# A change to a kernel

A Trainium2 kernel in Tile. Each change is traced through the code before it is run; then its result is given, and at the end why.

## The inputs

From the reference program:

~~~python
kernel_name = 'mk_sandwich_d1_jaxref_r2_320b6b'
_drawn_inputs = setup_inputs
def setup_inputs(seed: int=0):
    np.random.seed(seed)
    _w = jnp.asarray
    def _L0_attn_setup():
        import jax, jax.numpy as jnp
        import numpy as np
        D_MODEL = 512
        NUM_HEADS = 16
        HEAD_DIM = D_MODEL // NUM_HEADS
        ALPHA = 1.0
        key = jax.random.key(seed)
        ks = jax.random.split(key, 9)
        B, T, D = (2, 1024, D_MODEL)
        s = 1.0 / np.sqrt(D)
        inp = {'x': jax.random.normal(ks[0], (B, T, D), dtype=jnp.float32), 'Wq': jax.random.uniform(ks[1], (D, D), jnp.float32, -s, s), 'bq': jax.random.uniform(ks[2], (D,), jnp.float32, -s, s), 'Wk': jax.random.uniform(ks[3], (D, D), jnp.float32, -s, s), 'bk': jax.random.uniform(ks[4], (D,), jnp.float32, -s, s), 'Wv': jax.random.uniform(ks[5], (D, D), jnp.float32, -s, s), 'bv': jax.random.uniform(ks[6], (D,), jnp.float32, -s, s), 'Wo': jax.random.uniform(ks[7], (D, D), jnp.float32, -s, s), 'bo': jax.random.uniform(ks[8], (D,), jnp.float32, -s, s)}
        return inp
    _L0_attn_in = _L0_attn_setup()
    def _L0_ffn_setup():
        import jax, jax.numpy as jnp
        import numpy as np
        IN_FEATURES = 512
        ACT_BITS = 4
        def _hadamard(size: int) -> np.ndarray:
            h = np.array([[1.0]], dtype=np.float64)
            while h.shape[0] < size:
                h = np.block([[h, h], [h, -h]])
            return (h / np.sqrt(size)).astype(np.float32)
        def _quantize_activations(x, bits=ACT_BITS):
            pos = 2 ** (bits - 1) - 1
            neg = 2 ** (bits - 1)
            scale = jnp.clip(jnp.max(jnp.abs(jax.lax.stop_gradient(x)), axis=-1, keepdims=True), 1e-05) / pos
            q = jnp.clip(jnp.round(x / scale), -neg, pos) * scale
            return x + jax.lax.stop_gradient(q - x)
        def _ternary_quantize_ste(w):
            scale = jnp.clip(jnp.mean(jnp.abs(jax.lax.stop_gradient(w)), axis=1, keepdims=True), 1e-05)
            n = w / scale
            tern = jnp.where(n > 0.5, 1.0, jnp.where(n < -0.5, -1.0, 0.0))
            q = tern * scale
            return w + jax.lax.stop_gradient(q - w)
        key = jax.random.key(seed)
        k1, k2 = jax.random.split(key)
        x = jax.random.normal(k1, (8, 4096, IN_FEATURES), dtype=jnp.float32)
        bound = 1.0 / np.sqrt(IN_FEATURES)
        weight = jax.random.uniform(k2, (512, IN_FEATURES), dtype=jnp.float32, minval=-bound, maxval=bound)
        return {'x': x, 'weight': weight}
    _L0_ffn_in = _L0_ffn_setup()
    _d = {'L0_attn_x': _L0_attn_in['x'], 'L0_attn_Wq': _L0_attn_in['Wq'], 'L0_attn_bq': _L0_attn_in['bq'], 'L0_attn_Wk': _L0_attn_in['Wk'], 'L0_attn_bk': _L0_attn_in['bk'], 'L0_attn_Wv': _L0_attn_in['Wv'], 'L0_attn_bv': _L0_attn_in['bv'], 'L0_attn_Wo': _L0_attn_in['Wo'], 'L0_attn_bo': _L0_attn_in['bo'], 'L0_ffn_weight': _L0_ffn_in['weight']}
    _x0 = _d['L0_attn_x']
    _d['L0_attn_x'] = jax.random.normal(jax.random.fold_in(jax.random.key(seed), 1), (8, 1024, 512), dtype=_x0.dtype)
    del _x0
    return _d
def setup_inputs(seed=0):
    import zlib
    import numpy as np
    out = dict(_drawn_inputs(seed))
    spreads = {}
    factors = {}
    for name, (base, spread) in spreads.items():
        noise = np.random.default_rng([zlib.crc32(name.encode()), seed]).standard_normal(out[name].shape)
        drawn = base * np.exp(spread * noise) if base else spread * noise
        out[name] = jnp.asarray(drawn.astype(out[name].dtype))
    for name, factor in factors.items():
        out[name] = (out[name] * factor).astype(out[name].dtype)
    return out
~~~

## The kernel

This version passes the check below.

~~~python
import math
from contextlib import ExitStack
import concourse.bass as bass
import concourse.tile as tile
from concourse import mybir
from concourse.masks import make_identity
from concourse._compat import with_exitstack
F32 = mybir.dt.float32
BF16 = mybir.dt.bfloat16
I32 = mybir.dt.int32
AF = mybir.ActivationFunctionType
ALU = mybir.AluOpType
AX = mybir.AxisListType
P = 128
B, T, D = 8, 1024, 512
H, HD = 16, 32
KD = D // P
CT = 512
NCHUNK = T // CT
TPC = CT // P
HPG = P // HD
NG = H // HPG
EPS = 1e-5
SCALE_MIN = 1e-5
QPOS = 7.0
MASKED = -3.0e38
ROUND = 12582912.0
ROOT_HD = math.sqrt(HD)
SLACK = 1.01
BAND_LIMIT = 12.5
NORM, REST = 3, 12
@with_exitstack
def sandwich_kernel(
    ctx: ExitStack,
    tc: tile.TileContext,
    x: bass.AP,
    wqT: bass.AP,
    bq: bass.AP,
    wkT: bass.AP,
    bk: bass.AP,
    wvT: bass.AP,
    bv: bass.AP,
    woT: bass.AP,
    bo: bass.AP,
    wf: bass.AP,
    had: bass.AP,
    out: bass.AP,
):
    nc = tc.nc
    PSUM = bass.MemoryType.PSUM
    xf = x.rearrange("b t d -> (b t) d")
    of = out.rearrange("b t d -> (b t) d")
    const = ctx.enter_context(tc.tile_pool(name="const", bufs=1))
    ident = const.tile([P, P], F32, name="ident")
    make_identity(nc, ident)
    ident_bf = const.tile([P, P], BF16, name="ident_bf")
    nc.vector.tensor_copy(ident_bf, ident)
    neghalf = const.tile([P, TPC], F32, name="neghalf")
    nc.gpsimd.memset(neghalf, -0.5)
    round_col = const.tile([P, 1], F32, name="round_col")
    nc.gpsimd.memset(round_col, ROUND)
    half1 = const.tile([P, 1], F32, name="half1")
    nc.gpsimd.memset(half1, 0.5)
    ones = const.tile([P, P], F32, name="ones")
    nc.gpsimd.memset(ones, 1.0)
    decay_cols = const.tile([P, 2, 2], F32, name="decay_cols")
    for own in range(2):
        for h in range(2):
            nc.gpsimd.iota(
                decay_cols[:, own, h : h + 1],
                pattern=[[0, 1]],
                base=-(P // 4 + h * P // 2 + (0 if own else P)),
                channel_multiplier=1,
                allow_small_or_imprecise_dtypes=True,
            )
    nc.gpsimd.memset(decay_cols[P // 2 :, 1, 0:1], MASKED)
    head_rows = const.tile([P, HD], BF16, name="head_rows")
    nc.gpsimd.memset(head_rows, 0.0)
    for hh in range(HPG):
        nc.gpsimd.memset(head_rows[hh * HD : (hh + 1) * HD, hh * 8 : (hh + 1) * 8], 1.0)
    bq_sb = const.tile([P, KD], F32, name="bq_sb")
    bk_sb = const.tile([P, KD], F32, name="bk_sb")
    bvT_sb = const.tile([P, KD], F32, name="bvT_sb")
    had_sb = const.tile([P, P], F32, name="had_sb")
    had0_sb = const.tile([P, P], F32, name="had0_sb")
    bqk_step = const.tile([P, 2, 2], F32, name="bqk_step")
    bo2 = const.tile([P, D], F32, name="bo2")
    allmax = const.tile([P, 1], F32, name="allmax")
    nc.gpsimd.memset(allmax, 0.0)
    ternT = const.tile([P, KD, D], BF16, name="ternT")
    wscale_row = const.tile([P, D], F32, name="wscale_row")
    def rstd_of(small, var, n, name):
        r = small.tile([P, n], F32, tag=f"rstd{n}", name=name)
        nc.gpsimd.tensor_scalar(r, var, EPS, None, ALU.add)
        nc.gpsimd.tensor_tensor(r, r, neghalf[:, :n], ALU.pow)
        return r
    def stats(small, src, name):
        st = small.tile([P, 6], F32, tag="st", name=f"st_{name}")
        mv = small.tile([P, 2], F32, tag="mv", name=f"mv_{name}")
        nc.vector.bn_stats(st, src)
        nc.vector.bn_aggr(mv, st)
        return mv
    def norm_in(pools, row0, xnT, t, name):
        xc = pools.row.tile([P, D], F32, tag="xc", name=f"xc_{name}", bufs=2)
        nc.sync.dma_start(xc, xf[row0, :])
        yield
        mv = stats(pools.small, xc, f"n_{name}")
        r = rstd_of(pools.small, mv[:, 1:2], 1, f"rstd_n_{name}")
        xn = pools.row.tile([P, D], F32, tag="xn", name=f"xn_{name}", bufs=1)
        nmr = pools.small.tile([P, 1], F32, tag="nmr", name=f"nmr_{name}")
        nc.gpsimd.tensor_scalar(nmr, mv[:, 0:1], r, -1.0, ALU.mult, ALU.mult)
        nc.scalar.activation(xn, xc, AF.Identity, bias=nmr, scale=r)
        yield
        pt = pools.ps_m.tile([P, KD, P], F32, tag="pm", name=f"xnT_ps_{name}")
        for k in range(KD):
            nc.tensor.transpose(pt[:, k, :], xn[:, k * P : (k + 1) * P], ident)
        nc.scalar.copy(xnT[:, :, t * P : (t + 1) * P], pt)
        yield
    def project(pools, name, lhs, rhs):
        ps = pools.ps_m.tile([P, D], F32, tag="pm", name=f"{name}_ps")
        for k in range(KD):
            nc.tensor.matmul(ps, lhs(k), rhs(k), start=(k == 0), stop=(k == KD - 1))
        return ps
    def project_qk(pools, which, w, bias_sb, dst, xnT, o, n):
        osl = slice(o * P, (o + 1) * P)
        ps = project(pools, f"{which}_{n}_{o}", lambda k: w[:, k, osl], lambda k: xnT[:, k, :])
        nc.scalar.activation(dst[:, o, :], ps, AF.Identity, bias=bias_sb[:, o : o + 1])
    def project_v(pools, w, v, xnT, t, n):
        tsl = slice(t * P, (t + 1) * P)
        ps = project(pools, f"v_{n}_{t}", lambda k: xnT[:, k, tsl], lambda k: w[:, k, :])
        nc.scalar.copy(v[:, t, :], ps)
    def rest(pools, n, row0, oT):
        row, small = pools.row, pools.small
        xr = row.tile([P, D], F32, tag="xr", name=f"xr_{n}", bufs=2)
        nc.sync.dma_start(xr, xf[row0, :])
        yield
        ps = project(pools, f"o_{n}", oT, lambda k: wo_sb[:, k, :])
        yield
        y = row.tile([P, D], F32, tag="y", name=f"y_{n}", bufs=1)
        nc.vector.tensor_tensor(y, ps, bo2, ALU.add)
        mva = stats(small, y, f"a_{n}")
        ra = rstd_of(small, mva[:, 1:2], 1, f"rstd_a_{n}")
        ca = small.tile([P, 1], F32, tag="ca", name=f"ca_{n}")
        nc.gpsimd.tensor_scalar(ca, mva[:, 0:1], ra, -1.0, ALU.mult, ALU.mult)
        yield
        x1 = row.tile([P, D], F32, tag="x1", name=f"x1_{n}", bufs=3)
        nc.vector.scalar_tensor_tensor(x1, y, ra, xr, ALU.mult, ALU.add)
        half = D // 2
        u = row.tile([P, D], F32, tag="u", name=f"u_{n}", bufs=1)
        nc.vector.tensor_tensor(u[:, :half], x1[:, :half], x1[:, half:], ALU.add)
        nc.vector.tensor_tensor(u[:, half:], x1[:, :half], x1[:, half:], ALU.subtract)
        u4 = u.rearrange("p (a b c) -> p a b c", a=2, b=2)
        w = row.tile([P, 2, 2, P], F32, tag="w", name=f"w_{n}", bufs=1)
        nc.vector.tensor_tensor(w[:, :, 0, :], u4[:, :, 0, :], u4[:, :, 1, :], ALU.add)
        nc.vector.tensor_tensor(w[:, :, 1, :], u4[:, :, 0, :], u4[:, :, 1, :], ALU.subtract)
        yield
        pt = pools.ps_m.tile([P, KD, P], F32, tag="pm", name=f"wT_ps_{n}")
        for k in range(KD):
            nc.tensor.transpose(pt[:, k, :], w[:, k // 2, k % 2, :], ident)
        wT = row.tile([P, KD, P], F32, tag="wT", name=f"wT_{n}", bufs=1)
        nc.scalar.copy(wT, pt)
        yield
        xh = pools.ps_m.tile([P, D], F32, tag="pm", name=f"h_{n}_ps")
        for k in range(KD):
            nc.tensor.matmul(
                xh[:, k * P : (k + 1) * P],
                wT[:, k, :],
                had_sb if k else had0_sb,
                start=True,
                stop=True,
            )
        sq = row.tile([P, D], BF16, tag="xh2", name=f"xh2_{n}", bufs=1)
        var = small.tile([P, 1], F32, tag="var", name=f"var_{n}")
        nc.scalar.activation(sq, xh, AF.Square, accum_out=var)
        rb = small.tile([P, 1], F32, tag="rstd1", name=f"rstd_b_{n}")
        nc.gpsimd.tensor_scalar(rb, var, 1.0 / D, EPS, ALU.mult, ALU.add)
        nc.gpsimd.tensor_tensor(rb, rb, neghalf[:, :1], ALU.pow)
        yield
        sc = small.tile([P, 1], F32, tag="sc", name=f"sc_{n}")
        nc.vector.tensor_reduce(sc, xh, AX.X, ALU.max, apply_absolute_value=True)
        nc.vector.tensor_scalar(sc, sc, rb, SCALE_MIN, ALU.mult, ALU.max)
        isc = small.tile([P, 1], F32, tag="isc", name=f"isc_{n}")
        nc.vector.reciprocal(isc, sc)
        nc.vector.tensor_scalar(isc, isc, rb, QPOS, ALU.mult, ALU.mult)
        yield
        qf = row.tile([P, D], F32, tag="qf", name=f"qf_{n}", bufs=1)
        nc.scalar.activation(qf, xh, AF.Identity, bias=round_col, scale=isc)
        qi = row.tile([P, D], BF16, tag="qi", name=f"qi_{n}", bufs=1)
        nc.vector.tensor_scalar(qi, qf, ROUND, QPOS, ALU.subtract, ALU.min)
        yield
        pq = pools.ps_m.tile([P, KD, P], BF16, tag="pm", name=f"qiT_ps_{n}")
        for k in range(KD):
            nc.tensor.transpose(pq[:, k, :], qi[:, k * P : (k + 1) * P], ident_bf)
        qiT = row.tile([P, KD, P], BF16, tag="qiT", name=f"qiT_{n}", bufs=1)
        nc.scalar.copy(qiT, pq)
        yield
        acc = project(pools, f"f_{n}", lambda k: qiT[:, k, :], lambda k: ternT[:, k, :])
        yield
        y2 = row.tile([P, D], F32, tag="y2", name=f"y2_{n}", bufs=1)
        nc.vector.scalar_tensor_tensor(y2, acc, sc, wscale_row, ALU.mult, ALU.mult)
        mvc = stats(small, y2, f"c_{n}")
        rc = rstd_of(small, mvc[:, 1:2], 1, f"rstd_c_{n}")
        cc = small.tile([P, 1], F32, tag="cc", name=f"cc_{n}")
        nc.gpsimd.tensor_scalar(cc, mvc[:, 0:1], rc, -1.0, ALU.mult, ALU.mult)
        nc.gpsimd.tensor_tensor(cc, cc, ca, ALU.add)
        yield
        nc.scalar.activation(y2, y2, AF.Identity, bias=cc, scale=rc)
        nc.gpsimd.tensor_tensor(y2, y2, x1, ALU.add)
        nc.sync.dma_start(of[row0, :], y2)
        yield
    class Pools:
        pass
    def band():
        es = ExitStack()
        pools = Pools()
        pools.row = es.enter_context(tc.tile_pool(name="row", bufs=2))
        pools.small = es.enter_context(tc.tile_pool(name="small", bufs=4))
        big = es.enter_context(tc.tile_pool(name="big", bufs=2))
        wts = es.enter_context(tc.tile_pool(name="wts", bufs=1))
        pools.ps_m = es.enter_context(tc.tile_pool(name="ps_m", bufs=3, space=PSUM))
        ps_s = es.enter_context(tc.tile_pool(name="ps_s", bufs=1, space=PSUM))
        ps_a = es.enter_context(tc.tile_pool(name="ps_a", bufs=1, space=PSUM))
        small, row = pools.small, pools.row
        class Chunk:
            def __init__(self, at):
                self.at = at
                self.b, self.c = divmod(at, NCHUNK)
                self.n = f"{self.b}_{self.c}"
                self.rests = []
        def norm_tile(ch, t):
            if t == 0:
                ch.xnT = big.tile([P, KD, CT], F32, tag="xnT", name=f"xnT_{ch.n}")
            r0 = ch.b * T + ch.c * CT + t * P
            return norm_in(pools, slice(r0, r0 + P), ch.xnT, t, f"{ch.n}_{t}")
        def norms(ch, which, srcs):
            ps = pools.ps_m.tile([P, CT], F32, tag="pm", name=f"n{which}_{ch.n}")
            for g, sq in enumerate(srcs):
                nc.tensor.matmul(
                    ps[g * HD : (g + 1) * HD, :], head_rows, sq, start=True, stop=True
                )
            m = small.tile([P, 1], F32, tag=f"m{which}", name=f"m{which}_{ch.n}")
            nc.vector.tensor_reduce(m, ps, AX.X, ALU.max)
            return m
        def squares(ch, which, src):
            sq = row.tile([P, KD, CT], BF16, tag="sq", name=f"sq{which}_{ch.n}", bufs=1)
            for o in range(0, KD, 2):
                nc.scalar.activation(sq[:, o : o + 2, :], src[:, o : o + 2, :], AF.Square)
            return [sq[:, o, :] for o in range(KD)]
        HB = 2
        HW = HB * P
        class Weight:
            def __init__(self, w, name):
                self.w, self.name = w, name
                self.a11, self.a12 = w[:, :HB, :HW], w[:, HB:, :HW]
                self.a21, self.a22 = w[:, :HB, HW:], w[:, HB:, HW:]
            def combine(self, engine):
                made = []
                for i in (1, 2, 4):
                    made.append(wts.tile([P, HB, HW], F32, name=f"{self.name}_s{i}"))
                s1, s2, s4 = made
                engine.tensor_tensor(s1, self.a21, self.a22, ALU.add)
                engine.tensor_tensor(s2, s1, self.a11, ALU.subtract)
                engine.tensor_tensor(s4, self.a12, s2, ALU.subtract)
                engine.tensor_tensor(self.a21, self.a11, self.a21, ALU.subtract)
                engine.tensor_scalar(self.a22, self.a22, -1.0, None, ALU.mult)
                self.parts = {
                    1: self.a11, 2: self.a12, 3: s4, 4: self.a22, 5: s1, 6: s2, 7: self.a21,
                }
        class Projections:
            ORDER = (1, 2, 6, 7, 5, 4, 3)
            def __init__(self, ch, before):
                self.ch, self.before, self.done = ch, before, 0
                ch.qT = big.tile([P, KD, CT], F32, tag="qT", name=f"qT_{ch.n}")
                ch.kT = big.tile([P, KD, CT], F32, tag="kT", name=f"kT_{ch.n}")
                ch.v = big.tile([P, TPC, D], F32, tag="v", name=f"v_{ch.n}")
            def combine(self, which):
                x = self.ch.xnT
                b11, b12 = x[:, :HB, :HW], x[:, :HB, HW:]
                b21, b22 = x[:, HB:, :HW], x[:, HB:, HW:]
                if which == 0:
                    t = big.tile([P, KD, HB, HW], F32, tag="T", name=f"T_{self.ch.n}", bufs=1)
                    self.t = t
                    nc.gpsimd.tensor_tensor(t[:, 0], b12, b11, ALU.subtract)
                    nc.gpsimd.tensor_tensor(t[:, 1], b22, t[:, 0], ALU.subtract)
                    self.parts = {1: b11, 2: b21, 3: b22, 5: t[:, 0], 6: t[:, 1]}
                else:
                    t = self.t
                    nc.gpsimd.tensor_tensor(t[:, 2], b22, b12, ALU.subtract)
                    nc.gpsimd.tensor_tensor(t[:, 3], t[:, 1], b21, ALU.subtract)
                    self.parts.update({7: t[:, 2], 4: t[:, 3]})
            def product(self):
                ch = self.ch
                kind, at = divmod(self.done, len(self.ORDER))
                self.done += 1
                which = self.ORDER[at]
                name = f"{'qkv'[kind]}{which}_{ch.n}"
                w, x = weights[kind].parts[which], self.parts[which]
                ps = pools.ps_m.tile([P, HB, HW], F32, tag="pm", name=f"{name}_ps")
                for o in range(HB):
                    osl = slice(o * P, (o + 1) * P)
                    for i in range(HB):
                        a, b = (x, w) if kind == 2 else (w, x)
                        nc.tensor.matmul(
                            ps[:, o, :], a[:, i, osl], b[:, i, :], start=(i == 0), stop=(i == HB - 1)
                        )
                dst = (ch.qT, ch.kT, ch.v)[kind]
                lo, hi = slice(0, HB), slice(HB, KD)
                left, right = slice(0, HW), slice(HW, 2 * HW)
                c11, c22 = dst[:, lo, left], dst[:, hi, right]
                c12, c21 = dst[:, lo, right], dst[:, hi, left]
                if kind == 2:
                    c12, c21 = c21, c12
                if which == 1:
                    self.u = row.tile([P, HB, HW], F32, tag="u2", name=f"u2_{name}", bufs=2)
                    if kind == 2:
                        nc.scalar.copy(self.u, ps)
                    else:
                        for o in range(HB):
                            nc.scalar.activation(
                                self.u[:, o, :],
                                ps[:, o, :],
                                AF.Identity,
                                bias=(bq_sb, bk_sb)[kind][:, o : o + 1],
                            )
                elif which == 2:
                    nc.vector.tensor_tensor(c11, ps, self.u, ALU.add)
                elif which == 6:
                    nc.vector.tensor_tensor(self.u, ps, self.u, ALU.add)
                elif which == 7:
                    self.u3 = row.tile([P, HB, HW], F32, tag="u3", name=f"u3_{name}", bufs=1)
                    if kind == 2:
                        nc.vector.tensor_tensor(self.u3, ps, self.u, ALU.add)
                    else:
                        for o in range(HB):
                            nc.vector.scalar_tensor_tensor(
                                self.u3[:, o, :],
                                ps[:, o, :],
                                bqk_step[:, kind, o : o + 1],
                                self.u[:, o, :],
                                ALU.add,
                                ALU.add,
                            )
                elif which == 5:
                    nc.vector.tensor_tensor(c22, ps, self.u3, ALU.add)
                    nc.vector.tensor_tensor(self.u, ps, self.u, ALU.add)
                elif which == 4:
                    nc.vector.tensor_tensor(c21, ps, self.u3, ALU.add)
                else:
                    nc.vector.tensor_tensor(c12, ps, self.u, ALU.add)
            def square(self):
                ch = self.ch
                self.sq = squares(ch, "k", ch.kT) if self.done >= 14 else squares(ch, "q", ch.qT)
            def bound(self):
                ch, before = self.ch, self.before
                if self.done < 14:
                    ch.mq = norms(ch, "q", self.sq)
                    return
                ch.mk = norms(ch, "k", self.sq)
                self.multiply()
            def multiply(self):
                ch, before = self.ch, self.before
                if ch.c:
                    mk = small.tile([P, 1], F32, tag="mkb", name=f"mkb_{ch.n}")
                    nc.vector.tensor_tensor(mk, ch.mk, before.mk, ALU.max)
                    mb = small.tile([P, 1], F32, tag="mb", name=f"mb_{ch.n}")
                    nc.vector.tensor_tensor(mb, ch.mq, before.mq, ALU.max)
                    nc.vector.tensor_tensor(mb, mb, mk, ALU.mult)
                    nc.vector.tensor_tensor(allmax, allmax, mb, ALU.max)
                else:
                    mk = ch.mk
                m2 = small.tile([P, 1], F32, tag="m2", name=f"m2_{ch.n}")
                nc.vector.tensor_tensor(m2, ch.mq, mk, ALU.mult)
                self.diag = diagonal(m2, ch.n)
            def shift(self):
                ch = self.ch
                shift = small.tile([P, 1], F32, tag="shift", name=f"shift_{ch.n}")
                nc.gpsimd.tensor_tensor(shift, spread_max(self.diag, ch.n), half1, ALU.pow)
                nc.gpsimd.tensor_scalar(shift, shift, -SLACK, -0.5, ALU.mult, ALU.add)
                nc.gpsimd.tensor_scalar(shift, shift, ROUND, None, ALU.add)
                nc.gpsimd.tensor_scalar(shift, shift, ROUND, None, ALU.subtract)
                ch.bias = small.tile([P, 2, 2], F32, tag="bias", name=f"bias_{ch.n}")
                nc.gpsimd.tensor_scalar(ch.bias, decay_cols, shift, None, ALU.add)
        def diagonal(col, n):
            diag = row.tile([P, P], F32, tag="diag", name=f"diag_{n}", bufs=1)
            nc.vector.tensor_scalar(diag, ident, col, None, ALU.mult)
            return diag
        def spread_max(diag, n):
            ps = pools.ps_m.tile([P, P], F32, tag="pm", name=f"m_ps_{n}")
            nc.tensor.matmul(ps, ones, diag, start=True, stop=True)
            m = small.tile([P, 1], F32, tag="spread", name=f"spread_{n}")
            nc.vector.tensor_reduce(m, ps, AX.X, ALU.max)
            return m
        class Unit:
            def __init__(self, ch, before, u):
                self.ch, self.before = ch, before
                self.half, self.g = divmod(u, NG)
                self.oT = ch.oT[self.half]
                self.n = f"{ch.n}_{self.half}_{self.g}"
                self.first = ch.c == 0 and self.half == 0
            def keys(self, which):
                m = 2 * self.half + which
                return (self.before, TPC - 1) if m < 0 else (self.ch, m)
            PARTS = ((0, 0, 2 * P, P), (-1, 0, P, 0), (1, P, P, 3 * P))
            def parts(self):
                return [p for p in self.PARTS if not (self.first and p[0] < 0)]
            def scores(self):
                ch, g = self.ch, self.g
                q0 = 2 * self.half * P
                s = ps_s.tile([P, HPG, 4 * P], F32, tag="s", name=f"s_{self.n}")
                for which, qc, w, sc in self.parts():
                    kc, at = self.keys(which)
                    for hh in range(HPG):
                        hsl = slice(hh * HD, (hh + 1) * HD)
                        nc.tensor.matmul(
                            s[:, hh, sc : sc + w],
                            kc.kT[hsl, g, at * P : (at + 1) * P],
                            ch.qT[hsl, g, q0 + qc : q0 + qc + w],
                            start=True,
                            stop=True,
                        )
                pr = big.tile([P, HPG, 2, 2, P], F32, tag="pr", name=f"pr_{self.n}")
                s5 = s.rearrange("p h (r o c) -> p h r o c", r=2, o=2)
                for own in range(2):
                    r0 = 1 if self.first and not own else 0
                    for h in range(2):
                        cols = slice(h * P // 2, (h + 1) * P // 2)
                        nc.scalar.activation(
                            pr[:, :, r0:, own, cols],
                            s5[:, :, r0:, own, cols],
                            AF.Exp,
                            bias=ch.bias[:, own, h : h + 1],
                        )
                self.pr = pr
            def mask(self):
                own = self.pr[:, :, :, 1, :]
                nc.gpsimd.affine_select(
                    out=own,
                    in_=own,
                    compare_op=ALU.is_ge,
                    fill=0.0,
                    base=0,
                    pattern=[[0, HPG], [0, 2], [1, P]],
                    channel_multiplier=-1,
                )
            def add_keys(self):
                self.both = big.tile([P, HPG, 2, P], F32, tag="both", name=f"both_{self.n}", bufs=1)
                pr, r0 = self.pr, 1 if self.first else 0
                nc.gpsimd.tensor_tensor(
                    self.both[:, :, r0:], pr[:, :, r0:, 0, :], pr[:, :, r0:, 1, :], ALU.add
                )
                if self.first:
                    nc.scalar.copy(self.both[:, :, 0], pr[:, :, 0, 1, :])
            def values(self):
                av = ps_a.tile([P, 2, 2 * P], F32, tag="av", name=f"av_{self.n}")
                pr = self.pr.rearrange("p h r o c -> p h (r o c)")
                parts = self.parts()
                for at_part, (which, qc, w, sc) in enumerate(parts):
                    kc, at = self.keys(which)
                    for hh in range(HPG):
                        h = self.g * HPG + hh
                        nc.tensor.matmul(
                            av[hh * HD : (hh + 1) * HD, 0, qc : qc + w],
                            kc.v[:, at, h * HD : (h + 1) * HD],
                            pr[:, hh, sc : sc + w],
                            start=(at_part == 0),
                            stop=(at_part == len(parts) - 1),
                            skip_group_check=True,
                        )
                for hh in range(HPG):
                    nc.tensor.matmul(
                        av[hh * HD : (hh + 1) * HD, 1, :],
                        ones[:, :HD],
                        self.both[:, hh].rearrange("p r c -> p (r c)"),
                        start=True,
                        stop=True,
                        skip_group_check=True,
                    )
                self.av = av
            def divide(self):
                av = self.av
                nblk = 2 * P // HD
                st = row.tile([P, nblk, HD], F32, tag="st", name=f"sumT_{self.n}", bufs=1)
                nc.vector.transpose(st.rearrange("p b c -> p (b c)"), av[:, 1, :])
                rc = small.tile([P, nblk], F32, tag="rc", name=f"rc_{self.n}")
                nc.vector.reciprocal(rc, st[:, :, 0])
                rn = row.tile([P, nblk, HD], F32, tag="rn", name=f"rn_{self.n}", bufs=1)
                nc.vector.transpose(rn, rc.unsqueeze(2).to_broadcast([P, nblk, HD]))
                nc.vector.tensor_tensor(
                    self.oT[:, self.g, :], av[:, 0, :], rn.rearrange("p b c -> p (b c)"), ALU.mult
                )
        chunks = [Chunk(at) for at in range(B * NCHUNK)]
        def start_rest(ch, t):
            half, tt = divmod(t, 2)
            oT = ch.oT[half]
            r0 = ch.b * T + ch.c * CT + t * P
            return rest(
                pools,
                f"{ch.n}_{t}",
                slice(r0, r0 + P),
                lambda k: oT[:, k, tt * P : (tt + 1) * P],
            )
        x0 = big.tile([P, TPC, D], F32, tag="pr", name="x0")
        for t in range(TPC):
            nc.sync.dma_start(x0[:, t, :], xf[t * P : (t + 1) * P, :])
        ahead_norms = [norm_tile(chunks[1], t) for t in range(TPC)]
        for g in ahead_norms[:3]:
            next(g)
        wq_sb, wk_sb, wv_sb, wf_sb = load_weights(wts, big)
        weights = [Weight(w, n) for w, n in ((wq_sb, "wq"), (wk_sb, "wk"), (wv_sb, "wv"))]
        ch = chunks[0]
        ch.xnT = big.tile([P, KD, CT], F32, tag="xnT", name=f"xnT_{ch.n}")
        mv = small.tile([P, TPC, 2], F32, tag="mv4", name="mv_x0", bufs=1)
        for t in range(TPC):
            st = small.tile([P, 6], F32, tag="st", name=f"st_x0_{t}")
            nc.vector.bn_stats(st, x0[:, t, :])
            nc.vector.bn_aggr(mv[:, t, :], st)
        r = rstd_of(small, mv[:, :, 1], TPC, "rstd_x0")
        for t in range(TPC):
            xn = row.tile([P, D], F32, tag="xn", name=f"xn_{ch.n}_{t}", bufs=1)
            nc.vector.tensor_scalar(
                xn, x0[:, t, :], mv[:, t, 0:1], r[:, t : t + 1], ALU.subtract, ALU.mult
            )
            pt = pools.ps_m.tile([P, KD, P], F32, tag="pm", name=f"xnT_ps_{ch.n}_{t}")
            for k in range(KD):
                nc.tensor.transpose(pt[:, k, :], xn[:, k * P : (k + 1) * P], ident)
            nc.scalar.copy(ch.xnT[:, :, t * P : (t + 1) * P], pt)
        first = Projections(ch, None)
        prep = prepare(pools, wf_sb)
        transposing = None
        for i in range(3 * KD):
            if i in (1, 3, 5, 7):
                transposing = ahead_norms.pop(0)
                if i == 7:
                    next(transposing)
                next(transposing)
            which, o = divmod(i, KD)
            if which == 0:
                project_qk(pools, "k", wk_sb, bk_sb, ch.kT, ch.xnT, o, ch.n)
            elif which == 1:
                project_qk(pools, "q", wq_sb, bq_sb, ch.qT, ch.xnT, o, ch.n)
            else:
                project_v(pools, wv_sb, ch.v, ch.xnT, o, ch.n)
            if i == 1:
                prepare_q(wq_sb)
                nc.gpsimd.tensor_tensor(bqk_step[:, 0], bq_sb[:, HB:], bq_sb[:, :HB], ALU.subtract)
                nc.gpsimd.tensor_tensor(bqk_step[:, 1], bk_sb[:, HB:], bk_sb[:, :HB], ALU.subtract)
            if i == KD - 1:
                weights[1].combine(nc.gpsimd)
                sqk = squares(ch, "k", ch.kT)
            elif i == KD:
                ch.mk = norms(ch, "k", sqk)
            elif i == 2 * KD - 1:
                weights[0].combine(nc.gpsimd)
                first.sq = squares(ch, "q", ch.qT)
            elif i == 2 * KD:
                ch.mq = norms(ch, "q", first.sq)
                first.multiply()
            elif i == 2 * KD + 1:
                first.shift()
            if i in (2, 4, 6, 8):
                next(transposing)
            if i >= 2 * KD - 1:
                next(prep)
        for _ in prep:
            pass
        def steps(gen, count):
            for _ in range(count):
                if gen is not None:
                    next(gen)
        def products(proj, count):
            for _ in range(count):
                if proj:
                    proj.product()
        def ahead(gens):
            held = None
            for g in gens:
                next(g)
                if held:
                    yield held
                held = g
            yield held
            while True:
                yield None
        norms_due = ahead(norm_tile(ch, t) for ch in chunks[2:] for t in range(TPC))
        rests_due = ahead(start_rest(ch, t) for ch in chunks for t in range(TPC))
        unit = None
        rest_a = rest_b = None
        for at, ch in enumerate(chunks):
            before = chunks[at - 1] if ch.c else None
            nxt = chunks[at + 1] if at + 1 < len(chunks) else None
            proj = Projections(nxt, ch if nxt.c else None) if nxt else None
            ch.oT = [
                big.tile([P, NG, 2 * P], F32, tag="oT", name=f"oT_{ch.n}_{half}")
                for half in range(2)
            ]
            for u in range(0, 2 * NG, 2):
                new = Unit(ch, before, u)
                new.scores()
                if proj and u == 0:
                    proj.combine(0)
                if unit:
                    unit.values()
                    unit.divide()
                unit = new
                steps(rest_a, 1)
                unit.mask()
                unit.add_keys()
                if proj and u == 0:
                    proj.combine(1)
                products(proj, 1)
                norm = next(norms_due)
                steps(norm, 1)
                products(proj, 1)
                rest_b = rest_a
                steps(rest_b, 1)
                rest_a = next(rests_due) if at or u >= 4 else None
                steps(rest_a, 1)
                if proj and u == 6:
                    proj.bound()
                steps(rest_b, 1)
                steps(rest_a, 1)
                if at == 0 and u == 0:
                    weights[2].combine(nc.vector)
                new = Unit(ch, before, u + 1)
                new.scores()
                if proj and u == 6:
                    proj.shift()
                products(proj, 1)
                steps(rest_b, 1)
                new.mask()
                steps(rest_a, 1)
                if proj and u == 2:
                    proj.square()
                unit.values()
                new.add_keys()
                unit.divide()
                unit = new
                steps(rest_b, 1)
                steps(rest_a, 1)
                steps(norm, 1)
                products(proj, 1)
                if proj and u == 2:
                    proj.bound()
                products(proj, 2 if u == 6 else 1)
                steps(rest_a, 1)
                if proj and u == 4:
                    proj.square()
                steps(rest_a, 1)
            if at == len(chunks) - 2:
                okm = spread_max(diagonal(allmax, "all"), "all")
                nc.vector.tensor_scalar(ok, okm, (BAND_LIMIT / SLACK) ** 2, None, ALU.is_le)
        unit.values()
        unit.divide()
        tails = {"r": rest_a, "a": next(rests_due), "b": next(rests_due)}
        for which in "rrarbarabraabaabbabababbabb":
            next(tails[which])
        es.close()
    def general():
        es = ExitStack()
        pools = Pools()
        pools.row = es.enter_context(tc.tile_pool(name="g_row", bufs=2))
        pools.small = es.enter_context(tc.tile_pool(name="g_small", bufs=4))
        big = es.enter_context(tc.tile_pool(name="g_big", bufs=2))
        pools.ps_m = es.enter_context(tc.tile_pool(name="g_ps_m", bufs=3, space=PSUM))
        ps_s = es.enter_context(tc.tile_pool(name="g_ps_s", bufs=2, space=PSUM))
        ps_a = es.enter_context(tc.tile_pool(name="g_ps_a", bufs=1, space=PSUM))
        small, row = pools.small, pools.row
        gw = es.enter_context(tc.tile_pool(name="g_w", bufs=1))
        wq_sb, wk_sb, wv_sb = (
            load_weight(w, n, nc.sync, gw) for w, n in ((wqT, "g_wq"), (wkT, "g_wk"), (wvT, "g_wv"))
        )
        prepare_q(wq_sb, False)
        decay = big.tile([P, T], F32, name="decay", bufs=1)
        nc.gpsimd.iota(
            decay,
            pattern=[[1, T]],
            base=P - T,
            channel_multiplier=-1,
            allow_small_or_imprecise_dtypes=True,
        )
        nc.gpsimd.affine_select(
            out=decay,
            in_=decay,
            compare_op=ALU.is_ge,
            fill=MASKED,
            base=T - P,
            pattern=[[-1, T]],
            channel_multiplier=1,
        )
        def attention(ib, qT, kTs, vs):
            nb = ib + 1
            width = nb * P
            qsl = slice((ib % TPC) * P, (ib % TPC + 1) * P)
            sums = small.tile([P, H], F32, tag="sums", name=f"g_sums_{ib}")
            av = ps_a.tile([P, NG, P], F32, tag="av", name=f"g_av_{ib}")
            for g in range(NG):
                prs = []
                mx = small.tile([P, HPG], F32, tag="mx", name=f"g_mx_{ib}_{g}")
                for hh in range(HPG):
                    hsl = slice(hh * HD, (hh + 1) * HD)
                    s = ps_s.tile([P, T], F32, tag="s", name=f"g_s_{ib}_{g}_{hh}")
                    for c in range(ib // TPC + 1):
                        w = min(CT, width - c * CT)
                        nc.tensor.matmul(
                            s[:, c * CT : c * CT + w],
                            qT[hsl, g, qsl],
                            kTs[c][hsl, g, :w],
                            start=True,
                            stop=True,
                        )
                    pr = row.tile([P, T], F32, tag="pr", name=f"g_pr_{ib}_{g}_{hh}", bufs=5)
                    prs.append(pr)
                    nc.vector.tensor_tensor_reduce(
                        out=pr[:, :width],
                        in0=s[:, :width],
                        in1=decay[:, T - width :],
                        scale=1.0,
                        scalar=MASKED,
                        op0=ALU.add,
                        op1=ALU.max,
                        accum_out=mx[:, hh : hh + 1],
                    )
                nc.vector.tensor_scalar(mx, mx, -1.0, None, ALU.mult)
                for hh in range(HPG):
                    h = g * HPG + hh
                    nc.scalar.activation(
                        prs[hh][:, :width],
                        prs[hh][:, :width],
                        AF.Exp,
                        bias=mx[:, hh : hh + 1],
                        accum_out=sums[:, h : h + 1],
                    )
                for jb in range(nb):
                    pt = pools.ps_m.tile([P, HPG, P], F32, tag="pm", name=f"g_pT_ps_{ib}_{g}_{jb}")
                    for hh in range(HPG):
                        nc.tensor.transpose(pt[:, hh, :], prs[hh][:, jb * P : (jb + 1) * P], ident)
                    prT = row.tile([P, HPG, P], F32, tag="prT", name=f"g_prT_{ib}_{g}_{jb}", bufs=3)
                    nc.vector.tensor_copy(prT, pt)
                    for hh in range(HPG):
                        h = g * HPG + hh
                        nc.tensor.matmul(
                            av[hh * HD : (hh + 1) * HD, g, :],
                            vs[jb // TPC][:, jb % TPC, h * HD : (h + 1) * HD],
                            prT[:, hh, :],
                            start=(jb == 0),
                            stop=(jb == nb - 1),
                        )
            nc.vector.reciprocal(sums, sums)
            rsw = row.tile([P, H, HD], F32, tag="rsw", name=f"g_rsw_{ib}", bufs=1)
            nc.vector.tensor_copy(rsw, sums.unsqueeze(2).to_broadcast([P, H, HD]))
            rp = pools.ps_m.tile([P, NG, P], F32, tag="pm", name=f"g_rp_{ib}")
            for g in range(NG):
                nc.tensor.matmul(
                    rp[:, g, :],
                    rsw[:, g * HPG : (g + 1) * HPG, :].rearrange("p h d -> p (h d)"),
                    ident,
                    start=True,
                    stop=True,
                )
            rn = row.tile([P, NG, P], F32, tag="rn", name=f"g_rn_{ib}", bufs=1)
            nc.scalar.copy(rn, rp)
            oT = row.tile([P, NG, P], F32, tag="oT", name=f"g_oT_{ib}", bufs=2)
            nc.vector.tensor_tensor(oT, av, rn, ALU.mult)
            return oT
        with tc.For_i(0, B, 1) as b:
            kTs, vs = [], []
            for c in range(NCHUNK):
                n = f"g_{c}"
                xnT = big.tile([P, KD, CT], F32, tag="xnT", name=f"xnT_{n}", bufs=1)
                for t in range(TPC):
                    row0 = bass.ds(b * T + (c * CT + t * P), P)
                    for _ in norm_in(pools, row0, xnT, t, f"{n}_{t}"):
                        pass
                qT = big.tile([P, KD, CT], F32, tag="qT", name=f"qT_{n}", bufs=1)
                kT = big.tile([P, KD, CT], F32, tag="kT", name=f"kT_{n}")
                v = big.tile([P, TPC, D], F32, tag="v", name=f"v_{n}")
                kTs.append(kT)
                vs.append(v)
                for o in range(KD):
                    project_qk(pools, "k", wk_sb, bk_sb, kT, xnT, o, n)
                    project_qk(pools, "q", wq_sb, bq_sb, qT, xnT, o, n)
                for t in range(TPC):
                    project_v(pools, wv_sb, v, xnT, t, n)
                for t in range(TPC):
                    ib = c * TPC + t
                    oT = attention(ib, qT, kTs, vs)
                    for _ in rest(
                        pools, f"g_{ib}", bass.ds(b * T + ib * P, P), lambda k: oT[:, k, :]
                    ):
                        pass
        es.close()
    def load_weight(w, name, dma, pool, tag=None):
        s = pool.tile([P, KD, D], F32, name=name, **({"tag": tag} if tag else {}))
        for k in range(KD):
            dma.dma_start(s[:, k, :], w[k * P : (k + 1) * P, :])
        return s
    wo_sb = const.tile([P, KD, D], F32, name="wo_sb")
    def load_weights(wts, big):
        wk_sb = load_weight(wkT, "wk_sb", nc.scalar, wts)
        nc.scalar.dma_start(bk_sb, bk)
        nc.scalar.dma_start(bq_sb, bq)
        wq_sb = load_weight(wqT, "wq_sb", nc.sync, wts)
        wf_sb = load_weight(wf, "wf_sb", nc.sync, big, "pr")
        wv_sb = load_weight(wvT, "wv_sb", nc.sync, wts)
        for k in range(KD):
            nc.sync.dma_start(wo_sb[:, k, :], woT[k * P : (k + 1) * P, :])
        nc.sync.dma_start(bvT_sb, bv.rearrange("(k p) -> p k", p=P))
        nc.sync.dma_start(bo2, bo.partition_broadcast(P))
        nc.sync.dma_start(had_sb, had[0:P, 0:P])
        return wq_sb, wk_sb, wv_sb, wf_sb
    def prepare_q(wq_sb, bias=True):
        for k in range(KD):
            nc.scalar.mul(wq_sb[:, k, :], wq_sb[:, k, :], 1.0 / ROOT_HD)
        if bias:
            nc.gpsimd.tensor_scalar(bq_sb, bq_sb, 1.0 / ROOT_HD, None, ALU.mult)
    def prepare(pools, wf_sb):
        row, w = pools.row, wf_sb
        ws = const.tile([P, KD], F32, name="wscale")
        nc.vector.tensor_reduce(ws, w, AX.X, ALU.add, apply_absolute_value=True)
        nc.vector.tensor_scalar(ws, ws, 1.0 / D, SCALE_MIN, ALU.mult, ALU.max)
        hi = const.tile([P, KD], F32, name="wscale_hi")
        lo = const.tile([P, KD], F32, name="wscale_lo")
        nc.vector.tensor_scalar(hi, ws, 0.5, None, ALU.mult)
        nc.vector.tensor_scalar(lo, ws, -0.5, None, ALU.mult)
        diag = row.tile([P, KD, P], F32, tag="u", name="wdiag", bufs=1)
        terns = []
        for k in range(KD):
            below = row.tile([P, D], F32, tag="y", name=f"below_{k}", bufs=1)
            nc.vector.tensor_scalar(below, w[:, k, :], lo[:, k : k + 1], None, ALU.is_lt)
            tern = row.tile([P, D], BF16, tag=("qi", "qiT")[k % 2], name=f"tern_{k}", bufs=1)
            nc.vector.scalar_tensor_tensor(
                tern, w[:, k, :], hi[:, k : k + 1], below, ALU.is_gt, ALU.subtract
            )
            nc.vector.tensor_scalar(
                diag[:, k, :], ident, ws[:, k : k + 1], 1.0 / QPOS, ALU.mult, ALU.mult
            )
            terns.append(tern)
            if k % 2:
                yield
                for kk in (k - 1, k):
                    pt = pools.ps_m.tile([P, KD, P], BF16, tag="pm", name=f"ternT_ps_{kk}")
                    for i in range(KD):
                        nc.tensor.transpose(pt[:, i, :], terns[kk][:, i * P : (i + 1) * P], ident_bf)
                    nc.vector.tensor_copy(ternT[:, :, kk * P : (kk + 1) * P], pt)
        yield
        nc.vector.tensor_copy(had0_sb, had_sb)
        nc.vector.memset(had0_sb[:, 0:1], 0.0)
        pr = pools.ps_m.tile([P, D], F32, tag="pm", name="wscale_ps")
        nc.tensor.matmul(pr, ones, diag.rearrange("p k q -> p (k q)"), start=True, stop=True)
        nc.vector.tensor_copy(wscale_row, pr)
        bvw = row.tile([P, KD, P], F32, tag="wT", name="bvw", bufs=1)
        nc.vector.tensor_copy(bvw, bvT_sb.unsqueeze(2).to_broadcast([P, KD, P]))
        yield
        ps = project(pools, "bo2", lambda k: bvw[:, k, :], lambda k: wo_sb[:, k, :])
        nc.vector.tensor_tensor(bo2, ps, bo2, ALU.add)
        yield
    ok = const.tile([P, 1], I32, name="ok")
    with tc.manual_schedule():
        band()
    flag = nc.values_load(ok[0:1, 0:1], min_val=0, max_val=1)
    with tc.If(flag < 1):
        general()
def _hadamard(size):
    import numpy as np
    h = np.array([[1.0]], dtype=np.float64)
    while h.shape[0] < size:
        h = np.block([[h, h], [h, -h]])
    return (h / np.sqrt(size)).astype(np.float32)
def kernel(**inputs):
    import numpy as np
    import concourse.bacc as bacc
    from concourse.bass_utils import run_bass_kernel_spmd
    i = {k.split("_", 2)[2]: np.asarray(a) for k, a in inputs.items()}
    given = {
        "x": i["x"],
        "wqT": i["Wq"].T,
        "bq": i["bq"].reshape(KD, P).T,
        "wkT": i["Wk"].T,
        "bk": i["bk"].reshape(KD, P).T,
        "wvT": i["Wv"].T,
        "bv": i["bv"],
        "woT": i["Wo"].T,
        "bo": i["bo"],
        "wf": i["weight"],
        "had": _hadamard(D),
    }
    nc = bacc.Bacc("TRN2", target_bir_lowering=False, num_devices=1)
    arrays, args = {}, []
    for name, a in given.items():
        a = np.ascontiguousarray(a)
        arrays[f"in_{name}"] = a
        args.append(
            nc.dram_tensor(f"in_{name}", a.shape, mybir.dt.from_np(a.dtype), kind="ExternalInput").ap()
        )
    args.append(nc.dram_tensor("out_0", (B, T, D), F32, kind="ExternalOutput").ap())
    with tile.TileContext(nc) as tc:
        sandwich_kernel(tc, *args)
    r = run_bass_kernel_spmd(nc, [arrays], core_ids=[0])
    return r.results[0]["out_0"]
~~~

## The check

Each version is built for the chip and then run in the instruction-level simulator with its race detector on. The run must end, and the outputs must be finite and agree with the reference within bounds. A version can fail by a data race, a semaphore race, a deadlock, NaN or inf, wrong values, a read of memory that it has not written, or a refusal by the build. The simulator fills memory that was never written with NaN and refuses most reads of bytes that still belong to an earlier tile. Tile gives a tile its slot at its first write; tiles of one tag take their slots in the order in which the code first writes them, while other ready work may be reordered; a deadlock over slots is found when the kernel is built.

## Change 1, to the kernel above

~~~diff
--- before.py
+++ after.py
@@ -28,7 +28,7 @@
 ROOT_HD = math.sqrt(HD)
 SLACK = 1.01
 BAND_LIMIT = 12.5
-NORM, REST = 3, 12
+NORM, REST = 3, 13
 @with_exitstack
 def sandwich_kernel(
     ctx: ExitStack,
@@ -198,6 +198,7 @@
         yield
         y2 = row.tile([P, D], F32, tag="y2", name=f"y2_{n}", bufs=1)
         nc.vector.scalar_tensor_tensor(y2, acc, sc, wscale_row, ALU.mult, ALU.mult)
+        yield
         mvc = stats(small, y2, f"c_{n}")
         rc = rstd_of(small, mvc[:, 1:2], 1, f"rstd_c_{n}")
         cc = small.tile([P, 1], F32, tag="cc", name=f"cc_{n}")
@@ -269,7 +270,7 @@
         class Projections:
             ORDER = (1, 2, 6, 7, 5, 4, 3)
             def __init__(self, ch, before):
-                self.ch, self.before, self.done = ch, before, 0
+                self.ch, self.before, self.done, self.undrained = ch, before, 0, []
                 ch.qT = big.tile([P, KD, CT], F32, tag="qT", name=f"qT_{ch.n}")
                 ch.kT = big.tile([P, KD, CT], F32, tag="kT", name=f"kT_{ch.n}")
                 ch.v = big.tile([P, TPC, D], F32, tag="v", name=f"v_{ch.n}")
@@ -289,7 +290,6 @@
                     nc.gpsimd.tensor_tensor(t[:, 3], t[:, 1], b21, ALU.subtract)
                     self.parts.update({7: t[:, 2], 4: t[:, 3]})
             def product(self):
-                ch = self.ch
                 kind, at = divmod(self.done, len(self.ORDER))
                 self.done += 1
                 which = self.ORDER[at]
@@ -303,6 +303,10 @@
                         nc.tensor.matmul(
                             ps[:, o, :], a[:, i, osl], b[:, i, :], start=(i == 0), stop=(i == HB - 1)
                         )
+                self.undrained.append((kind, which, ps, name))
+            def drain(self):
+                ch = self.ch
+                kind, which, ps, name = self.undrained.pop(0)
                 dst = (ch.qT, ch.kT, ch.v)[kind]
                 lo, hi = slice(0, HB), slice(HB, KD)
                 left, right = slice(0, HW), slice(HW, 2 * HW)
@@ -571,6 +575,10 @@
             for _ in range(count):
                 if proj:
                     proj.product()
+        def drains(proj, count):
+            for _ in range(count):
+                if proj:
+                    proj.drain()
         def ahead(gens):
             held = None
             for g in gens:
@@ -608,9 +616,11 @@
                 if proj and u == 0:
                     proj.combine(1)
                 products(proj, 1)
+                drains(proj, 1)
                 norm = next(norms_due)
                 steps(norm, 1)
                 products(proj, 1)
+                drains(proj, 1)
                 rest_b = rest_a
                 steps(rest_b, 1)
                 rest_a = next(rests_due) if at or u >= 4 else None
@@ -629,6 +639,8 @@
                 steps(rest_b, 1)
                 new.mask()
                 steps(rest_a, 1)
+                steps(rest_b, 1)
+                drains(proj, 1)
                 if proj and u == 2:
                     proj.square()
                 unit.values()
@@ -639,9 +651,12 @@
                 steps(rest_a, 1)
                 steps(norm, 1)
                 products(proj, 1)
+                drains(proj, 1)
                 if proj and u == 2:
                     proj.bound()
-                products(proj, 2 if u == 6 else 1)
+                for _ in range(2 if u == 6 else 1):
+                    products(proj, 1)
+                    drains(proj, 1)
                 steps(rest_a, 1)
                 if proj and u == 4:
                     proj.square()
@@ -652,7 +667,7 @@
         unit.values()
         unit.divide()
         tails = {"r": rest_a, "a": next(rests_due), "b": next(rests_due)}
-        for which in "rrarbarabraabaabbabababbabb":
+        for which in "rrarbarrabraabaabbababaabbabbb":
             next(tails[which])
         es.close()
     def general():
~~~

### Trace

1. The hunks in order.
- `NORM, REST = 3, 13`: a constant that no printed line reads.
- `rest`: a new `yield` after the `y2` write from `acc`. It touches `pm`, `y2`, `sc`, `ca`, `rstd1`.
- `Projections.__init__`: a new list `undrained`.
- `product`: loses `ch = self.ch` and ends with an append.
- `drain`: new method holding the old evacuation code.
- `drains` helper: new.
- Loop: each product is followed by a drain, except the third of a trip, which drains after an extra `steps(rest_b, 1)`.
- Last pair of products: product and drain alternate.
- Tail string: 27 characters become 30.

2. Does `product` still resolve `ch`? The untouched line `name = f"{'qkv'[kind]}{which}_{ch.n}"` reads it. `product` no longer assigns `ch`, so Python takes it from the enclosing `band`, which assigns `ch = chunks[0]` and then `for at, ch in enumerate(chunks)`. The name exists, but means the current chunk, not `self.ch`.
- What depends on it? In `product` only the label. Operands come from `weights[kind].parts[which]` and `self.parts[which]`, and the destination is chosen in `drain`, which begins `ch = self.ch`.
- Labels: at=0 gives `q1_0_0_ps`, at=1 gives `q1_0_1_ps`; each chunk but the last (at=15, where `proj` is None) has one set of 21. The prologue's labels are `q_0_0_0_ps`, `v_0_0_0_ps`, which differ. The harm is a misleading label and no wrong byte.

3. Do drains match products in count and order? A trip has products 1, 1, 1, 1, 1, and one more at u=6: 5+5+5+6 = 21 = 3 x 7. Every product has one drain before the next product, so `undrained` never holds more than one entry, and `pop(0)` gives kind and which in ORDER.
- `self.u` is made at which=1 and read at 2, 6, 5, 3; `self.u3` is made at 7 and read at 5 and 4. The sequence is as before.
- When `proj` is None (at=15), both helpers do nothing.

4. Can a reader of qT or kT now run ahead of a drain?
- `proj.square()` at u=2 follows `drains(proj, 1)`: done is 5+3 = 8, drained 8, so all seven q products are written. done < 14 selects q.
- `bound` at u=2: done 9, q.
- `square` at u=4: done 15, drained 15, so all 14 q and k products are written.
- `bound` at u=6: done 17, selects k.
- The last v drain ends inside the u=6 loop, before the next chunk's scores.

5. Can the next chunk overwrite kT or v still in use (`bufs=2`)? The next kT first gets a write at product index 8 (k, which=2), the fourth product of u=2. Old keys are read by half-0 units 0 to 3, and unit 3's `new.scores()` stands before the third product of u=2. v's first write is index 15, the first product of u=6; unit 3's `values()` is issued in trip u=4. Drains only become later, so this closes.

6. Does every `rest` generator get exactly 13 steps? The yields in `rest`: xr, o, ca, w, wT, rb, isc, qi, qiT, acc, y2, cc, store = 13.
- Supply: `ahead` 1; six `rest_a` steps in its own trip (2 to 7); the next trip's opening step 8; then as `rest_b` 9, 10, 11, the added 12, and 13. The total is 13.
- At at=0 the first is taken at u=4; earlier `steps(None, 1)` is skipped. The loop takes 2 + 15 x 4 = 62 of 64, leaving two.

7. PSUM: does the held third product exceed the three `pm` slots, or wait on itself? Order in a trip: step 9 (pq, copied at once), step 2 of a (o), at u=6 the norms tile (reduced at once), step 10 of b (acc), step 3 of a reads o, then scores, at u=6 spread (reduced at once), product 3, step 11 reads acc, mask, step 4 of a, step 12 of b, drain.
- At product 3 the live tiles are acc and product 3, with spread already reduced in written order. If slots rotate, acc has only spread and product 3 after it before its read; three slots suffice.
- Between product 3 and its drain no `pm` tile is first written: steps 11, 4 and 12 have none.
- o is followed by norms and acc before step 3 reads it; again three.
- xh lives from step 6 to step 8 of the next trip. In that span only the `okm` spread tile of at=14 allocates. Closed.
- Banks: 3 + 4 + 1 = 8, unchanged.

8. Is there a cycle over engine order? The Vector queue now holds y2, x1/u/w, stats, then the drain. y2 needs acc, whose matmuls stand before product 3's on TensorE. x1 needs `ra` from GpSimd, issued in step 3. `new.mask()` needs only exps already issued. Nothing between waits on product 3's slot. `values()` comes after the drain and touches the `av` bank. Every dependency points back in written order.

9. Rotating SBUF tags with the longer chain.
- `y2` (bufs 1): written at step 11, stored at step 13, all in one trip; the next one's step 11 is a trip later.
- `x1` (bufs 3): made at step 4, read at step 13; a's step 4 overlaps b's old x1: two live.
- `rstd1` (bufs 4): in the loop rc is made at step 12 and used at 13 with no allocation between; ra is made at 3 and used at 4.
- `ca` (bufs 4): step 3 to step 12, two live. `sc` is read at step 11, before the split. `cc` goes from 12 to 13.
- The new yield leaves `mvc` and `cc` inside one step. GpSimd's `cc` work reads SBUF only.

10. The tail string. Spelled out as `rrarbarrab raabaabbab abaabbabbb`: r at 1, 2, 4, 7, 8, 11 = 6; a at 3, 6, 9, 12, 13, 15, 16, 19, 21, 23, 24, 27 = 12; b at 5, 10, 14, 17, 18, 20, 22, 25, 26, 28, 29, 30 = 12. r had 7 done and reaches 13; a and b had 1 and reach 13. No StopIteration, no missing store.

11. Tail slots. r8 frees xh; r9; a2 takes o_a; r10 takes acc; b2 takes o_b: three live, exactly full. Then a3 frees o_a, r11 frees acc, and b3 (10) frees o_b before a5 (12) allocates.
- `y`: a4 (9) reads before b3 (10) writes. `w`: a5 (12) before b4 (14). `wT`: a6 (13) before b5 (17). `qi`: a9 (19) before b8 (22). `qiT`: a10 (21) before b9 (25). `y2`: r13 (11) before a11 (23), a13 (27) before b11 (28).
- xh_a runs 13 to 16 with b5 at 17; xh_b 18 to 22 overlaps pq_a and acc_a: at most three. With rotation, b9 takes xh_b's slot after b8. Closed.

12. Operand legality: no instruction is added, only moved. Vector reads one PSUM tensor per instruction, as the Trainium skill's PSUM page requires, and the drains keep `ps` plus SBUF operands.

13. Weighing: the closure over `ch` is the likeliest trap and reaches labels only. The riskiest new access is the delayed read of product 3's bank, closed by `drains(proj, 1)` standing before every later `pm` allocation and before `proj.square()`. Step and tail counts agree at 13 and 30. The forecast is a pass.

Verdict before the run: it passes the check (chance of passing: 95 in 100).

### Result

The version passed the check.

## Why change 1 passed

A near version deadlocked:

~~~text
DeadlockException: Deadlock detected!
Tile y2_7_1_3_15074 (needed by I-15075, InstTensorScalarPtr from kernel.py::200) is waiting for a slot of tag 'y2' of pool 'row' (bufs=1); all of that tag's slots are held by y2_7_1_2_15067.
If the tiles on a line above must be live at the same time, raise bufs= for their tag or give some of them another tag.
  line 911, in kernel: with tile.TileContext(nc) as tc:
~~~

From that version to this one:

~~~diff
--- before.py
+++ after.py
@@ -668,5 +668,5 @@
         unit.divide()
         tails = {"r": rest_a, "a": next(rests_due), "b": next(rests_due)}
-        for which in "rrrarbarabraabaabbababbabbab":
+        for which in "rrarbarrabraabaabbababaabbabbb":
             next(tails[which])
         es.close()
~~~

The easiest place to break was the tail string. With the added `yield`, `rest` has 13 steps: `y2` is first written in step 11 and last read by `nc.sync.dma_start(of[row0, :], y2)` in step 13. Its tag has `bufs=1` and the Vector queue keeps its written order under `tc.manual_schedule()`, so stream a must take step 12, whose stats read `y2` on Vector, before stream b takes step 11. Both enter the tail with one step done.

In "rrarbarrabraabaabbababaabbabbb", a reaches step 11 at character 23 and step 13 at 27; b reaches step 11 at 28. The totals are r 6, a 12 and b 12, so every stream finishes.

The near string "rrrarbarabraabaabbababbabbab" gives r 6, a 11 and b 11. There b reaches step 11 at character 26, before a's step 12 at 27, and a's step 13 never comes. The message names this pair: `y2_7_1_3` (b) waits while `y2_7_1_2` (a) holds the only slot. The two versions differ in this line alone.

The rule that decides it, that under `tc.manual_schedule()` a one-slot tag needs the earlier tile's accesses on an engine written before the later tile's first write on that same engine, rests on the message and the code's `bufs=1`. The delayed drains hold too: each product is drained before the next, and before `proj.square()`.

On a chip. No chip run of this version is shown, and a pass in the simulator leaves that open.

The trace in hindsight. The forecast was right. Steps 10 and 11 decided it: counts 6, 12 and 12 recount correctly, and "a13 (27) before b11 (28)" is exactly the order that the near version lacks. The 13 yields, 21 products, 62 streams taken in the loop and eight PSUM banks also recount correctly. Two details are wrong without changing the outcome. Step 3 lists the reads of `self.u` as 2, 6, 5 and 3, but the branch `elif which == 7:` reads it too, between 6 and 5. Step 8 puts the delayed drain on the Vector queue in every trip, but at u=2 the third product is index 7 (k, which=1), whose drain is two `nc.scalar.activation` calls; they too wait only on work written before them. The pass settles the step 7 and 11 slot counts that come out exactly full at three `pm` tiles, and the step 2 label doubt.

To carry over. When a yield is added to a generator whose instances are interleaved by a hand-written schedule, recount each instance's steps, and for every one-slot tag check that the earlier instance's last access is scheduled before the later one's first write.
